# A change to a kernel

A Trainium2 kernel in raw Bass. Each change is traced through the code before it is run; then its result is given, and at the end why.

## The inputs

From the reference program:

~~~python
kernel_name = 'mk_sandwich_d1_jaxref_r8_0d89ff'
~~~

The reference program's inputs, by name, type and shape:

~~~text
L0_attn_x: float32 [16, 256, 128]
L0_attn_w_qkv: float32 [128, 384]
L0_attn_w_out: float32 [128, 128]
L0_attn_b_out: float32 [128]
L0_ffn_ln1_w: float32 [2, 128]
L0_ffn_ln1_b: float32 [2, 128]
L0_ffn_ln2_w: float32 [2, 128]
L0_ffn_ln2_b: float32 [2, 128]
L0_ffn_wq: float32 [2, 128, 128]
L0_ffn_wk: float32 [2, 128, 128]
L0_ffn_wv: float32 [2, 128, 128]
L0_ffn_wo: float32 [2, 128, 128]
L0_ffn_bq: float32 [2, 128]
L0_ffn_bk: float32 [2, 128]
L0_ffn_bv: float32 [2, 128]
L0_ffn_bo: float32 [2, 128]
L0_ffn_gate_w: float32 [2, 128, 8]
L0_ffn_gate_b: float32 [2, 8]
L0_ffn_e_w1: float32 [2, 8, 128, 512]
L0_ffn_e_b1: float32 [2, 8, 512]
L0_ffn_e_w2: float32 [2, 8, 512, 128]
L0_ffn_e_b2: float32 [2, 8, 128]
~~~

## The kernel

This version passes the check below. Parts that the changes do not touch are left out, as marked.

~~~python
from contextlib import ExitStack
import numpy as np
import concourse.bass as bass
from concourse import mybir
ALU = mybir.AluOpType
ACT = mybir.ActivationFunctionType
AX = mybir.AxisListType
F32 = mybir.dt.float32
BF16 = mybir.dt.bfloat16
I32 = mybir.dt.int32
P = 128
H = 16
HD = P // H
HG = 4
NG = H // HG
E = 8
TOP = 2
EPS = 1e-5
SCALE = float(HD) ** -0.5
MASKED = -1e30
TERM = [(0, 0), (0, 1), (0, 2), (1, 0), (1, 1), (2, 0)]
TERMS = len(TERM)
ROWS = TERMS * HD
SHIFT = P - 2
NPRE, NRSTD, NRES, NSPLIT = 4, 4, 14, 3
STACK_DMAS = TERMS
def need(eng, sem, value):
    if isinstance(value, int) and value <= 0:
        return
    eng.wait_ge(sem, value)
def build(nc, x_in, w_qk, w_v, w_o, b_qk, b_v, b_o, ln1, ln2, gate_w, gate_b, e_w1, e_b1, e_w2, e_b2, out):
    B, T, D = x_in.shape
    assert D == P and T == 2 * P and B % 2 == 0 and B >= 8
    L, _, _, DFF = e_w1.shape
    FC = DFF // P
    NT = B * 2
    pe, act, dve, pool, sp = nc.tensor, nc.scalar, nc.vector, nc.gpsimd, nc.sync
    with ExitStack() as ctx:
        def sb(name, shape, dt=F32):
            return ctx.enter_context(nc.sbuf_tensor(name, shape, dt))
        def sem(name):
            return ctx.enter_context(nc.semaphore(name))
        bank = [ctx.enter_context(nc.psum_tensor(f"bank{i}", [P, 512], F32)) for i in range(8)]
        max_bank, exp_bank = bank[0:2], bank[2:4]
        pv_bank, pre_bank, mid_bank, post_bank = bank[4:8]
        x_all = sb("x_all", [P, NT, P])
        f_all = sb("f_all", [P, NT, P])
        hT_all = sb("hT_all", [P, NT * P])
        wqk_s = sb("wqk_s", [P, 3, 2, P])
# ... lines 50 to 52 left out
        bv_s = sb("bv_s", [P, 3, P])
        bo_s = sb("bo_s", [P, 3, P])
        ln1_s = sb("ln1_s", [P, 3, 2])
        ln2_s = sb("ln2_s", [P, L, 2])
        gw_s = sb("gw_s", [P, L, E])
        gb_s = sb("gb_s", [P, L, E])
# ... lines 59 to 62 left out
        ident = sb("ident", [P, P])
# ... lines 64 to 68 left out
        pre_st = sb("pre_st", [P, 2, 6])
        pre_mv = sb("pre_mv", [P, 2, 2, 2])
        pre_r = sb("pre_r", [P, 2, 2])
        xn = sb("xn", [P, 2, 2, P])
        xT = sb("xT", [P, 2, T])
# ... lines 74 to 77 left out
        vaug = sb("vaug", [P, 2, 2, H, 32])
# ... lines 79 to 87 left out
        att = sb("att", [P, 2, 2, P])
        post_st = sb("post_st", [P, 2, 6])
        post_mv = sb("post_mv", [P, 2, 2, 2])
        post_r = sb("post_r", [P, 2, 2])
        st2 = sb("st2", [P, 2, 6])
        mv2 = sb("mv2", [P, 2, 2, 2])
        r2 = sb("r2", [P, 2, 2])
        hn = sb("hn", [P, 2, 2, P])
        hT = sb("hT", [P, 2, T])
        logits = sb("logits", [P, NT, E])
        hmean = sb("hmean", [P, B])
# ... lines 99 to 110 left out
        x_first, x_rest = sem("x_first"), sem("x_rest")
        small_ld = sem("small_ld")
        expert_ld = [sem("expert_ld0"), sem("expert_ld1")]
        pre_stats, pre_rstd, xn_ok = sem("pre_stats"), sem("pre_rstd"), sem("xn_ok")
        xT_ps, xT_sb, qk_ps, v_ps = sem("xT_ps"), sem("xT_sb"), sem("qk_ps"), sem("v_ps")
        qkf_sb, split, v_sb = sem("qkf_sb"), sem("split"), sem("v_sb")
# ... lines 117 to 119 left out
        maxT_ps, mT_sb = sem("maxT_ps"), sem("mT_sb")
        sT_ps, exp_done, sel_done, pv_ps, ot_sb = sem("sT_ps"), sem("exp_done"), sem("sel_done"), sem("pv_ps"), sem("ot_sb")
        o1_ps, attn_n, o2_ps, onT_sb, o3_ps = sem("o1_ps"), sem("attn_n"), sem("o2_ps"), sem("onT_sb"), sem("o3_ps")
        res, post_rstd = sem("res"), sem("post_rstd")
        hT_ps, hT_sb, hT_kept, lg_ps, lg_sb = sem("hT_ps"), sem("hT_sb"), sem("hT_kept"), sem("lg_ps"), sem("lg_sb")
# ... lines 125 to 127 left out
        cw_copied, cwT_ps, cwT_sb, b2_ps, b2_add = sem("cw_copied"), sem("cwT_ps"), sem("cwT_sb"), sem("b2_ps"), sem("b2_add")
        fin_v, fin_p, fin_n, fin_x, out_dma = sem("fin_v"), sem("fin_p"), sem("fin_n"), sem("fin_x"), sem("out_dma")
        SMALL = 12 * 16
# ... lines 131 to 133 left out
            def __init__(self, v, par, phase):
                self.v, self.par, self.phase = v, par, phase
                self.b = v - phase * B
        def item(step, d):
            n, par, phase, lo, hi = step
            if isinstance(n, int):
                v = n + d
                return Item(v, v % 2, v // B) if lo <= v < hi else None
            return Item(n + d, (par + d) % 2, phase)
        def group(step, k, lag):
            d, g = divmod(k - lag, NG)
            return item(step, d), g
        def run_steps(eng, slot, lo, hi):
            def peeled(a, b):
                for n in range(a, b):
                    for k in range(NG):
                        slot((n, n % 2, None, lo, hi), k)
# ... lines 151 to 160 left out
        def alone(eng):
            eng.sem_inc(waited, 1)
        def unit(i, g, u):
            return 12 * i.v + 3 * g + u + 1
        def stack_ready(i):
            return 8 * STACK_DMAS * (i.v + (2 if i.par == 0 else 1))
        def rows_ready(i, g):
            return 32 * i.v + 16 * (g // 2 + 1)
        def pe_max(i, g, u):
            p0 = HG * g
            if g == 0 and u == 0:
                pe.wait_ge(stack_dma[i.par], stack_ready(i))
            need(pe, max_done, unit(i, g, u) - 2)
            bk = max_bank[(g + u) % 2]
            q, k = stack[0:SHIFT, i.par, :, 0], stack[0:SHIFT, i.par, :, 1]
            if u == 0:
                o = bk[:].rearrange("p (h k) -> p h k", h=HG)
                nc.tensor.matmul(o, identb[:], maskneg[:], start=True, stop=False, skip_group_check=True)
                for h in range(HG):
                    m = nc.tensor.matmul(o[:, h], q[:, p0 + h, 0:P], k[:, p0 + h, 0:P],
                                         start=False, stop=True, skip_group_check=True)
            else:
                o = bk[:].rearrange("p (h k) -> p h k", h=2)
                nc.tensor.matmul(o[:, :, P:T], identb[:], maskneg[:, 0:2], start=True, stop=False,
                                 skip_group_check=True)
                for h in range(2):
                    hh = p0 + 2 * (u - 1) + h
                    m = nc.tensor.matmul(o[:, h], q[:, hh, P:T], k[:, hh, :],
                                         start=False, stop=True, skip_group_check=True)
            m.then_inc(max_ps, 1)
# ... lines 191 to 207 left out
        def pe_values(i, g, half):
            G = 4 * i.v + g
            if half == 0:
                need(pe, v_sb, i.v + 1)
                pe.wait_ge(sel_done, 2 * G + 2)
                need(pe, ot_sb, G)
            for h in range(2 * half, 2 * half + 2):
                head = HG * g + h
                o = pv_bank[32 * h:32 * h + 32, 0:T]
                nc.tensor.matmul(o, vaug[:, i.par, 0, head], prob0[:, g % 2, h], start=True, stop=False,
                                 skip_group_check=True)
                m = nc.tensor.matmul(o[:, P:T], vaug[:, i.par, 1, head], prob1[:, g % 2, h],
                                     start=False, stop=True, skip_group_check=True)
            if half == 1:
                m.then_inc(pv_ps, 1)
        def pe_max_T(i, g):
            G = 4 * i.v + g
            pe.wait_ge(negmax, 2 * G + 2)
            need(pe, mT_sb, G)
            o = mid_bank[0:2 * HG, 0:P].bitcast(BF16)
            for qb in range(2):
                m = nc.tensor.transpose(o[:, qb * P:(qb + 1) * P],
                                        mparts[:, g % 2, qb].rearrange("p a h -> p (a h)"), identb[:])
            m.then_inc(maxT_ps, 1)
        def pe_xT(i):
            pe.wait_ge(xn_ok, 2 * i.v + 2)
            need(pe, qkf_sb, 4 * i.v)
            for j in range(2):
                m = nc.tensor.transpose(pre_bank[:, j * P:(j + 1) * P], xn[:, i.par, j], ident[:])
            m.then_inc(xT_ps, 1)
        def pe_qk(i):
            pe.wait_ge(xT_sb, i.v + 1)
            for t in range(2):
                m = nc.tensor.matmul(pre_bank[:, t * T:(t + 1) * T], wqk_s[:, i.phase, t], xT[:, i.par],
                                     start=True, stop=True)
            m.then_inc(qk_ps, 1)
        def pe_v(i):
            need(pe, mT_sb, 4 * i.v - 2)
            for j in range(2):
                m = nc.tensor.matmul(mid_bank[:, j * P:(j + 1) * P], xT[:, i.par, j * P:(j + 1) * P],
                                     wv_s[:, i.phase], start=True, stop=True)
            m.then_inc(v_ps, 1)
        def pe_o1(i, qb):
            if qb == 0:
                pe.wait_ge(ot_sb, 4 * i.v + 4)
                need(pe, res, NRES * (i.v - 1) + 1)
                before = Item(i.v - 1, 1 - i.par, (i.v - 1) // B if isinstance(i.v, int) else i.phase)
                if before.phase > 0:
                    need(pe, hT_sb, before.v - B + 1)
            else:
                pe.wait_ge(attn_n, 4 * i.v + 2)
            for g in range(NG):
                m = nc.tensor.transpose(post_bank[:, g * P:(g + 1) * P], oT[:, i.par, g, qb * P:(qb + 1) * P],
                                        ident[:])
            m.then_inc(o1_ps, 1)
        def pe_o2(i):
            pe.wait_ge(attn_n, 4 * i.v + 4)
            for qb in range(2):
                m = nc.tensor.transpose(post_bank[:, qb * P:(qb + 1) * P], on[:, i.par, qb], ident[:])
            m.then_inc(o2_ps, 1)
        def pe_o3(i):
            pe.wait_ge(onT_sb, i.v + 1)
            for qb in range(2):
                m = nc.tensor.matmul(post_bank[:, qb * P:(qb + 1) * P], onT[:, i.par, qb * P:(qb + 1) * P],
                                     wo_s[:, i.phase], start=True, stop=True)
            m.then_inc(o3_ps, 1)
        def pe_hT(i):
            pe.wait_ge(res, NRES * i.v + NRES)
            for j in range(2):
                m = nc.tensor.transpose(post_bank[:, j * P:(j + 1) * P], hn[:, i.par, j], ident[:])
            m.then_inc(hT_ps, 1)
        def pe_logits(i):
            pe.wait_ge(hT_sb, i.v - B + 1)
            at = 4 * i.v + 11
            pe.wait_ge(mT_sb, min(at, 8 * B) if isinstance(at, int) else at)
            for j in range(2):
                m = nc.tensor.matmul(mid_bank[:, j * E:(j + 1) * E], hT[:, i.par, j * P:(j + 1) * P],
                                     gw_s[:, 0], start=True, stop=True)
            m.then_inc(lg_ps, 1)
        def pe_slot(step, k):
            cur, nxt, nxt2, old, older = (item(step, d) for d in (0, 1, 2, -1, -2))
            (ie, ge), (iv, gv), (im, gm) = group(step, k, 2), group(step, k, 3), group(step, k, 1)
            if cur:
                pe_max(cur, k, 0)
            if ie:
                pe_scores(ie, ge, 0)
            if k == 0 and nxt:
                pe_qk(nxt)
            if k == 3 and old:
                pe_o1(old, 0)
            if im:
                if k == 3 and nxt:
                    pe.wait_ge(v_sb, nxt.v + 1)
                if k == 0 and im.phase == 1:
                    need(pe, lg_sb, im.v - B - 1)
                pe_max_T(im, gm)
            if cur:
                pe_max(cur, k, 1)
            if ie:
                pe_scores(ie, ge, 1)
            if iv:
                pe_values(iv, gv, 0)
            if k == 0 and older:
                pe_o2(older)
            if k == 2 and older and older.phase > 0:
                pe_hT(older)
            if cur:
                pe_max(cur, k, 2)
            if ie:
                pe_scores(ie, ge, 2)
            if iv:
                pe_values(iv, gv, 1)
            if k == 0 and older:
                pe_o3(older)
            if k == 2 and nxt:
                pe_v(nxt)
            if k == 3 and nxt2:
                pe_xT(nxt2)
            if k == 3 and older and older.phase == 1:
                pe_logits(older)
            if k == 3 and old:
                pe_o1(old, 1)
        def act_exp(i, g, u):
            act.wait_ge(sT_ps, unit(i, g, u))
            if u == 0:
                need(act, pv_ps, 4 * i.v + g - 1)
            bk = exp_bank[(g + u) % 2]
            if u == 0:
                o, s = prob1[:, g % 2].rearrange("p h q -> p (h q)"), bk[:]
            else:
                o, s = prob0[:, g % 2, 2 * u - 2:2 * u].rearrange("p h q -> p (h q)"), bk[:]
            nc.scalar.activation(o, s, ACT.Exp, scale=SCALE).then_inc(exp_done, 1)
        def act_oT(i, g):
            act.wait_ge(pv_ps, 4 * i.v + g + 1)
            if g == 0:
                need(act, o1_ps, 2 * (i.v - 2) + 2)
            nc.scalar.copy(oT[:, i.par, g], pv_bank[:, 0:T]).then_inc(ot_sb, 1)
        def act_qk(i, t):
            if t == 0:
                act.wait_ge(qk_ps, i.v + 1)
                need(act, split, NSPLIT * (i.v - 1) + 1)
                need(act, stack_dma[i.par], stack_ready(i) - 16 * STACK_DMAS)
            for o in (qkf[:, t], parts[:, i.par, t, 0]):
                nc.scalar.activation(o, pre_bank[:, t * T:(t + 1) * T], ACT.Identity,
                                     bias=bqk_s[:, i.phase, t:t + 1]).then_inc(qkf_sb, 1)
        def act_part(i):
            act.wait_ge(split, NSPLIT * i.v + 1)
            nc.scalar.copy(parts[:, i.par, :, 1], rest[:]).then_inc(split, 1)
        def act_slot(step, k):
# ... lines 357 to 368 left out
            if k == 0 and older:
                act.wait_ge(o2_ps, older.v + 1)
                need(act, o3_ps, older.v - 1)
                nc.scalar.copy(onT[:, older.par], post_bank[:, 0:T]).then_inc(onT_sb, 1)
            if ie:
                act_exp(ie, ge, 2)
            if k == 0 and nxt:
                act_qk(nxt, 1)
            if k == 3 and nxt2:
                act.wait_ge(xT_ps, nxt2.v + 1)
                need(act, v_ps, nxt2.v - 1)
                nc.scalar.activation(xT[:, nxt2.par], pre_bank[:, 0:T], ACT.Identity,
                                     scale=ln1_s[:, nxt2.phase, 0:1], bias=ln1_s[:, nxt2.phase, 1:2])\
                  .then_inc(xT_sb, 1)
            if k == 2 and older and older.phase > 0:
                act.wait_ge(hT_ps, older.v - B + 1)
                need(act, hT_kept, older.v - B - 1)
                if older.phase == 1:
                    need(act, lg_ps, older.v - B - 1)
                else:
                    need(act, lg_sb, older.v - B - 1)
                nc.scalar.activation(hT[:, older.par], post_bank[:, 0:T], ACT.Identity,
                                     scale=ln2_s[:, older.phase - 1, 0:1], bias=ln2_s[:, older.phase - 1, 1:2])\
                  .then_inc(hT_sb, 1)
        def dve_reduce(i, g, u):
            dve.wait_ge(max_ps, unit(i, g, u))
            if u == 0:
                need(dve, negmax, 2 * (4 * i.v + g) - 2)
            bk = max_bank[(g + u) % 2]
            if u == 0:
                o, s = negm[:, g % 2, 0], bk[:].rearrange("p (h k) -> p h k", h=HG)
            else:
                o, s = negm[:, g % 2, 1, 2 * u - 2:2 * u], bk[:].rearrange("p (h k) -> p h k", h=2)
            nc.vector.tensor_reduce(o, s, AX.X, ALU.max, negate=True).then_inc(max_done, 1)
        def dve_split_max(i, g):
            G = 4 * i.v + g
            dve.wait_ge(max_done, unit(i, g, 2))
            need(dve, maxT_ps, G - 1)
            nc.vector.tensor_copy(mparts[:, g % 2, :, 0], negm[:, g % 2]).then_inc(negmax, 1)
            dve.wait_ge(negmax, 2 * G + 1)
            nc.vector.tensor_tensor(mparts[:, g % 2, :, 1], negm[:, g % 2], mparts[:, g % 2, :, 0],
                                    ALU.subtract).then_inc(negmax, 1)
        def dve_mT(i, g):
            dve.wait_ge(maxT_ps, 4 * i.v + g + 1)
            need(dve, row_dma[g % 2], rows_ready(i, g) - 16)
            nc.vector.tensor_copy(mT[:, g % 2], mid_bank[0:2 * HG, 0:P].bitcast(BF16)).then_inc(mT_sb, 1)
        def dve_norm(i, qb):
            dve.wait_ge(o1_ps, 2 * i.v + qb + 1)
            o = post_bank[:].rearrange("p (h c) -> p h c", c=32)
            need(dve, o2_ps, i.v - 1)
            nc.vector.reciprocal(rden[:, qb], o[:, :, HD]).then_inc(attn_n, 1)
            dve.wait_ge(attn_n, 4 * i.v + 2 * qb + 1)
            nc.vector.tensor_tensor(on[:, i.par, qb].rearrange("p (h d) -> p h d", d=HD), o[:, :, 0:HD],
                                    rden[:, qb].unsqueeze(2).to_broadcast([P, H, HD]),
                                    ALU.mult).then_inc(attn_n, 1)
        def dve_stats(src, st, mv, s, base):
            need(dve, s, base)
            alone(dve)
            for j in range(2):
                nc.vector.bn_stats(st[:, j], src[j]).then_inc(s, 1)
            dve.wait_ge(s, base + 2)
            alone(dve)
            for j in range(2):
                nc.vector.bn_aggr(mv[:, j], st[:, j]).then_inc(s, 1)
        def tiles(t, i):
            return [t[:, bass.ds(2 * i.b + j, 1), :].rearrange("p a d -> p (a d)") for j in range(2)]
        def pair(t, i):
            return t[:, bass.ds(2 * i.b, 2), :]
        def dve_normal(dst, src, mv, r, s, last=1):
            for j in range(2):
                nc.vector.tensor_scalar(dst[j], src[j], mv[:, j, 0:1], r[:, j:j + 1],
                                        ALU.subtract, ALU.mult).then_inc(s, last if j else 1)
        def dve_residual(i):
            base = NRES * i.v
            dve.wait_ge(o3_ps, i.v + 1)
            nc.vector.tensor_tensor(att[:, i.par], post_bank[:, 0:T].rearrange("p (j d) -> p j d", j=2),
                                    bo_s[:, i.phase:i.phase + 1].to_broadcast([P, 2, P]),
                                    ALU.add).then_inc(res, 1)
            dve.wait_ge(res, base + 1)
            if i.phase > 0:
                nc.vector.tensor_tensor(pair(f_all, i), pair(f_all, i), att[:, i.par], ALU.add).then_inc(res, 1)
            src = tiles(f_all, i) if i.phase > 0 else [att[:, i.par, j] for j in range(2)]
            need(dve, post_rstd, NRSTD * (i.v - 2) + 2)
            dve_stats(src, post_st, post_mv[:, i.par], res, base + (2 if i.phase > 0 else 1))
        def dve_after(i):
            base = NRES * i.v
            dve.wait_ge(post_rstd, NRSTD * i.v + (2 if i.phase == 0 else NRSTD))
            if i.phase > 0:
                need(dve, hT_ps, i.v - B - 1)
                dve_normal([hn[:, i.par, j] for j in range(2)], tiles(f_all, i), post_mv[:, i.par],
                           post_r[:, i.par], res, NRES - 7)
                return
            att_j = [att[:, i.par, j] for j in range(2)]
            dve_normal(att_j, att_j, post_mv[:, i.par], post_r[:, i.par], res)
            dve.wait_ge(res, base + 7)
            nc.vector.tensor_tensor(pair(x_all, i), pair(x_all, i), att[:, i.par], ALU.add).then_inc(res, 1)
            need(dve, post_rstd, NRSTD * (i.v - 2) + 4)
            dve_stats(tiles(x_all, i), st2, mv2[:, i.par], res, base + 8)
        def dve_slot(step, k):
            cur, nxt, nxt2, old, older, oldest = (item(step, d) for d in (0, 1, 2, -1, -2, -3))
            im, gm = group(step, k, 1)
            if k == 3 and nxt:
                dve.wait_ge(v_ps, nxt.v + 1)
                need(dve, pv_ps, 4 * (nxt.v - 2) + 4)
                for j in range(2):
                    m = nc.vector.tensor_tensor(
                        vaug[:, nxt.par, j, :, 0:HD],
                        mid_bank[:, j * P:(j + 1) * P].rearrange("p (h d) -> p h d", h=H),
                        bv_s[:, nxt.phase].rearrange("p (h d) -> p h d", h=H), ALU.add)
                m.then_inc(v_sb, 1)
            if k == 0 and oldest and oldest.phase == 1:
                dve.wait_ge(lg_ps, oldest.v - B + 1)
                nc.vector.tensor_tensor(pair(logits, oldest),
                                        mid_bank[:, 0:2 * E].rearrange("p (j e) -> p j e", j=2),
                                        gb_s[:, 0:1].to_broadcast([P, 2, E]), ALU.add).then_inc(lg_sb, 1)
            if k == 0 and older:
                dve_norm(older, 1)
            if k == 3 and older and older.phase == 2:
                dve.wait_ge(hT_sb, older.v - B + 1)
                nc.vector.tensor_reduce(hmean[:, bass.ds(older.b, 1)], hT[:, older.par], AX.X,
                                        ALU.add).then_inc(lg_sb, 1)
            if cur:
                dve_reduce(cur, k, 0)
            if im:
                dve_mT(im, gm)
            if cur:
                dve_reduce(cur, k, 1)
            if k == 2 and older:
                dve_after(older)
            if k == 3 and nxt2:
                dve.wait_ge(pre_rstd, 2 * nxt2.v + 2)
                need(dve, xT_ps, nxt2.v - 1)
                dve_normal([xn[:, nxt2.par, j] for j in range(2)],
                           tiles(x_all if nxt2.phase == 0 else f_all, nxt2), pre_mv[:, nxt2.par],
                           pre_r[:, nxt2.par], xn_ok)
            if k == 1 and older:
                dve_residual(older)
            if k == 3 and old:
                dve_norm(old, 0)
            if cur:
                dve_reduce(cur, k, 2)
                dve_split_max(cur, k)
            if k == 3 and older and older.phase == 0:
                dve.wait_ge(post_rstd, NRSTD * older.v + NRSTD)
                dve_normal(tiles(f_all, older), tiles(x_all, older), mv2[:, older.par], r2[:, older.par], res)
            if k == 1 and nxt2:
                if nxt2.phase == 0:
                    dve.wait_ge(*((x_first, 16) if isinstance(nxt2.v, int) and nxt2.v < 4 else (x_rest, 16)))
                elif nxt2.phase == 1:
                    dve.wait_ge(res, NRES * (nxt2.v - B) + NRES)
                elif isinstance(nxt2.v, int) and nxt2.b == 0:
                    dve.wait_ge(b2_add, B)
                need(dve, pre_rstd, 2 * (nxt2.v - 2) + 2)
                dve_stats(tiles(x_all if nxt2.phase == 0 else f_all, nxt2), pre_st, pre_mv[:, nxt2.par],
                          pre_stats, NPRE * nxt2.v)
        def pool_rstd(mv, r, s, base, last=1):
            alone(pool)
            nc.gpsimd.tensor_scalar(r, mv[:, :, 1], EPS, None, ALU.add).then_inc(s, 1)
            pool.wait_ge(s, base + 1)
            nc.gpsimd.tensor_tensor(r, r, power[:], ALU.pow).then_inc(s, last)
        def pool_select(i, g, u):
            pool.wait_ge(exp_done, unit(i, g, 2 * u))
            alone(pool)
            t = prob1[:, g % 2] if u == 0 else prob0[:, g % 2, :, 0:P]
            nc.gpsimd.affine_select(out=t, in_=t, compare_op=ALU.is_ge, fill=0.0, base=0,
                                    pattern=[[0, HG], [1, P]], channel_multiplier=-1).then_inc(sel_done, 1)
        def pool_rest(i):
            base = NSPLIT * i.v
            pool.wait_ge(qkf_sb, 4 * i.v + 4)
            need(pool, split, base)
            alone(pool)
            nc.gpsimd.tensor_tensor(rest[:], qkf[:], parts[:, i.par, :, 0], ALU.subtract).then_inc(split, 1)
        def pool_part(i):
            pool.wait_ge(split, NSPLIT * i.v + 2)
            alone(pool)
            nc.gpsimd.tensor_tensor(parts[:, i.par, :, 2], rest[:], parts[:, i.par, :, 1],
                                    ALU.subtract).then_inc(split, 1)
        def pool_slot(step, k):
            nxt, nxt2, older = (item(step, d) for d in (1, 2, -2))
            ie, ge = group(step, k, 2)
            if k == 2 and nxt2:
                pool.wait_ge(pre_stats, NPRE * nxt2.v + 4)
                need(pool, xn_ok, 2 * (nxt2.v - 2) + 2)
                pool_rstd(pre_mv[:, nxt2.par], pre_r[:, nxt2.par], pre_rstd, 2 * nxt2.v)
            if k == 2 and older:
                pool.wait_ge(res, NRES * older.v + (5 if older.phase == 0 else 6))
                pool_rstd(post_mv[:, older.par], post_r[:, older.par], post_rstd, NRSTD * older.v,
                          1 if older.phase == 0 else NRSTD - 1)
            if k == 3 and older and older.phase == 0:
                pool.wait_ge(res, NRES * older.v + 12)
                pool_rstd(mv2[:, older.par], r2[:, older.par], post_rstd, NRSTD * older.v + 2)
            if ie:
                pool_select(ie, ge, 0)
                pool_select(ie, ge, 1)
            if k == 0 and nxt:
                pool_rest(nxt)
            if k == 1 and nxt:
                pool_part(nxt)
            if k == 3 and older and older.phase > 0:
                pool.wait_ge(hT_sb, older.v - B + 1)
                nc.gpsimd.tensor_copy(hT_all[:, bass.ds(older.b * T, T)], hT[:, older.par]).then_inc(hT_kept, 1)
        def sp_stack(i):
            sp.wait_ge(split, NSPLIT * i.v + NSPLIT)
            need(sp, sT_ps, 12 * (i.v - 2) + 12)
            alone(sp)
            qk = parts[:, i.par].rearrange("p w a t -> p (w a) t")
            for t, (a, b) in enumerate(TERM):
                sp.dma_start(stack[t * HD:(t + 1) * HD, i.par].rearrange("p h w t -> p (h w) t"),
                             qk[:, a:b + 4:b + 3 - a]).then_inc(stack_dma[i.par], 16)
        def sp_slot(step, k):
            nxt = item(step, 1)
            im, gm = group(step, k, 1)
            if im:
                sp.wait_ge(mT_sb, 4 * im.v + gm + 1)
                alone(sp)
                need(sp, sT_ps, 12 * (im.v - 2) + 3 * gm + 3)
                alone(sp)
                sp.dma_start(stack[SHIFT:P, im.par, HG * gm:HG * (gm + 1), 0],
                             mT[:, gm % 2, :]).then_inc(row_dma[gm % 2], 16)
            if k == 2 and nxt:
                sp_stack(nxt)
        block = ctx.enter_context(nc.Block())
        RUNS = [(0, 2 * B), (2 * B, 3 * B)]
        G0 = 19
        def dve_gate(layer):
            n = [G0 * layer]
            if layer == 0:
                dve.wait_ge(lg_sb, B)
                N, lg = NT, logits[:]
            else:
                N = B
                dve.wait_ge(lg_sb, 2 * B)
                spread = gtmp[:, 0, 0:B]
                nc.vector.tensor_tensor(spread, hmean[:].unsqueeze(2).to_broadcast([P, B, E]),
                                        gw_s[:, 1:2].to_broadcast([P, B, E]), ALU.mult).then_inc(gate_p, 1)
                dve.wait_ge(gate_p, 2)
                lg = logits[:, 0:B]
                nc.vector.scalar_tensor_tensor(out=lg, in0=pre_bank[:, 0:B * E].rearrange("p (b e) -> p b e", e=E),
                                               scalar=1.0 / T, in1=gb_s[:, 1:2].to_broadcast([P, B, E]),
                                               op0=ALU.mult, op1=ALU.add).then_inc(gate_p, 1)
                dve.wait_ge(gate_p, 3)
            def step(ins):
                n[0] += 1
                ins.then_inc(gate_v, 1)
                dve.wait_ge(gate_v, n[0])
            def wide(i):
                return gsm[:, i, 0:N].unsqueeze(2).to_broadcast([P, N, E])
# ... lines 616 to 641 left out
        def act_gate(layer):
            act.wait_ge(gate_v, G0 * layer + 12)
            N = NT if layer == 0 else B
            nc.scalar.activation(gsm[:, 5, 0:N], gsm[:, 4, 0:N], ACT.Exp).then_inc(gate_a, 1)
        def pe_gate():
            pe.wait_ge(gate_p, 1)
            nc.tensor.matmul(pre_bank[:, 0:B * E], ones[:], gtmp[:, 0, 0:B].rearrange("p b e -> p (b e)"),
                             start=True, stop=True).then_inc(gate_p, 1)
        JOBS = (E, TOP)
        def jobs(layer, b):
            return B * E * layer + JOBS[layer] * b
        def pe_hidden(layer, b, e):
            j = jobs(layer, b) + e
            if layer == 1:
                pe.wait_ge(w1_got, j - B * E + 1)
            need(pe, gelu_done, FC * (j - 1))
            for c in range(FC):
                w = (w1_s, w1_job)[layer][:, e, c * P:(c + 1) * P]
                m = nc.tensor.matmul(bank[2 * (e % 2) + c // 2][:, (c % 2) * T:(c % 2 + 1) * T],
                                     w, hT_all[:, bass.ds(b * T, T)], start=True, stop=True)
                if c % 2:
                    m.then_inc(h_ps, 1)
        def pe_output(layer, b, e):
            j = jobs(layer, b) + e
            if layer == 1:
                pe.wait_ge(w2_got, j - B * E + 1)
            pe.wait_ge(gelu_done, FC * j + FC)
            need(pe, acc, 2 * (j - 1))
            for t in range(2):
                for c in range(FC):
                    m = nc.tensor.matmul(bank[4 + e % 2][:, t * P:(t + 1) * P],
                                         hid[:, e % 2, c, t * P:(t + 1) * P], (w2_s, w2_job)[layer][:, e, c],
                                         start=(c == 0), stop=(c == FC - 1))
            m.then_inc(y_ps, 1)
# ... lines 676 to 728 left out
        def dve_expert_w1(b, r):
            e = nc.vector.value_load(chosen[0:1, r, bass.ds(b, 1)], min_val=0, max_val=E - 1)
            need(dve, h_ps, 2 * jobs(1, b - 1) + 2 * r + 2 if not isinstance(b, int) or b > 0 else 0)
            alone(dve)
            nc.vector.tensor_copy(w1_job[:, r:r + 1], w1_s[:, bass.ds(e, 1)]).then_inc(w1_got, 1)
            return e
        def dve_expert_w2(b, r, e):
            need(dve, y_ps, jobs(1, b - 1) + r + 1 if not isinstance(b, int) or b > 0 else 0)
            alone(dve)
            nc.vector.tensor_copy(w2_job[:, r:r + 1], w2_s[:, bass.ds(e, 1)])
            nc.vector.tensor_copy(b1_job[:, r:r + 1], b1_s[:, 1, bass.ds(e, 1)]).then_inc(w2_got, 1)
# ... lines 740 to 742 left out
                def weights(t):
                    at = 2 * b + t if layer == 0 else b
                    return cw[:, bass.ds(at, 1), :].rearrange("p a e -> p (a e)")
# ... lines 746 to 827 left out
            def load_experts(l):
                act.dma_start(w1_s[:], e_w1[l].rearrange("e d f -> d e f")).then_inc(expert_ld[l], 16)
                act.dma_start(w2_s[:].rearrange("p e c d -> p (e c) d"),
                              e_w2[l].rearrange("e (c p) d -> p (e c) d", p=P)).then_inc(expert_ld[l], 16)
# ... lines 832 to 841 left out
        def _(_):
            nc.vector.memset(stack[:, :, :, 1], 1.0).then_inc(vconst_ok, 1)
            nc.vector.memset(vaug[:], 0.0).then_inc(vconst_ok, 1)
            dve.wait_ge(vconst_ok, 2)
            nc.vector.memset(vaug[:, :, :, :, HD:HD + 1], 1.0).then_inc(vconst_ok, 1)
            nc.vector.memset(ones[:], 1.0).then_inc(vconst_ok, 1)
            dve.wait_ge(small_ld, SMALL)
# ... lines 849 to 853 left out
            dve_experts(1)
            dve.wait_ge(b2_add, 2 * B)
            def final(n):
                for par in range(2):
                    i = Item(n + par, par, 0)
                    dve_stats(tiles(f_all, i), st2, mv2[:, par], fin_v, 4 * i.v)
                for par in range(2):
                    i = Item(n + par, par, 0)
                    dve.wait_ge(fin_p, 2 * i.v + 2)
                    dve_normal([hn[:, par, j] for j in range(2)], tiles(f_all, i), mv2[:, par], r2[:, par], fin_n)
                    dve.wait_ge(fin_n, 2 * i.v + 2)
                    nc.vector.tensor_tensor(pair(x_all, i), pair(x_all, i), hn[:, par], ALU.add).then_inc(fin_x, 1)
            with dve.Fori(0, B - 1, 2) as n:
                final(n)
        @block.tensor
        def _(_):
            pe.wait_ge(const_ok, 7)
            pe.wait_ge(vconst_ok, 4)
            pe.wait_ge(small_ld, SMALL)
            run_steps(pe, pe_slot, *RUNS[0])
            pe_experts(0)
            run_steps(pe, pe_slot, *RUNS[1])
            pe_gate()
            pe_experts(1)
def kernel(**inputs):
# ... lines 879 to 884 left out
    def by_feature(w):
        return w.reshape(-1, H, HD).transpose(0, 2, 1).reshape(w.shape)
    def rows(vectors):
        return np.stack(vectors)
    def columns(vectors):
        return np.stack(vectors, axis=-1)
# ... lines 891 to 914 left out
    args = [nc.dram_tensor(k, v.shape, mybir.dt.from_np(v.dtype), kind="ExternalInput").ap()
            for k, v in arrays.items()]
    out = nc.dram_tensor("out", x.shape, F32, kind="ExternalOutput").ap()
# ... lines 918 to 921 left out
~~~

## The check

Each version is built for the chip and then run in the instruction-level simulator with its race detector on. The run must end, and the outputs must be finite and agree with the reference within bounds. A version can fail by a data race, a semaphore race, a deadlock, NaN or inf, wrong values, a read of memory that it has not written, or a refusal by the build. The simulator fills memory that was never written with NaN and refuses most reads of bytes that still belong to an earlier tile.

## Change 1, to the kernel above

~~~diff
--- before.py
+++ after.py
@@ -43,6 +43,7 @@
         bank = [ctx.enter_context(nc.psum_tensor(f"bank{i}", [P, 512], F32)) for i in range(8)]
         max_bank, exp_bank = bank[0:2], bank[2:4]
         pv_bank, pre_bank, mid_bank, post_bank = bank[4:8]
+        v_bank, lg_bank = post_bank[:, 0:T], post_bank[:, T:T + 2 * E]
         x_all = sb("x_all", [P, NT, P])
         f_all = sb("f_all", [P, NT, P])
         hT_all = sb("hT_all", [P, NT * P])
@@ -237,23 +238,21 @@
             m.then_inc(xT_ps, 1)
         def pe_qk(i):
             pe.wait_ge(xT_sb, i.v + 1)
+            if i.v - 4 >= B if isinstance(i.v, int) else i.phase > 0:
+                pe.wait_ge(hT_sb, i.v - 4 - B + 1)
             for t in range(2):
                 m = nc.tensor.matmul(pre_bank[:, t * T:(t + 1) * T], wqk_s[:, i.phase, t], xT[:, i.par],
                                      start=True, stop=True)
             m.then_inc(qk_ps, 1)
         def pe_v(i):
-            need(pe, mT_sb, 4 * i.v - 2)
             for j in range(2):
-                m = nc.tensor.matmul(mid_bank[:, j * P:(j + 1) * P], xT[:, i.par, j * P:(j + 1) * P],
+                m = nc.tensor.matmul(v_bank[:, j * P:(j + 1) * P], xT[:, i.par, j * P:(j + 1) * P],
                                      wv_s[:, i.phase], start=True, stop=True)
             m.then_inc(v_ps, 1)
         def pe_o1(i, qb):
             if qb == 0:
                 pe.wait_ge(ot_sb, 4 * i.v + 4)
                 need(pe, res, NRES * (i.v - 1) + 1)
-                before = Item(i.v - 1, 1 - i.par, (i.v - 1) // B if isinstance(i.v, int) else i.phase)
-                if before.phase > 0:
-                    need(pe, hT_sb, before.v - B + 1)
             else:
                 pe.wait_ge(attn_n, 4 * i.v + 2)
             for g in range(NG):
@@ -273,19 +272,20 @@
             m.then_inc(o3_ps, 1)
         def pe_hT(i):
             pe.wait_ge(res, NRES * i.v + NRES)
+            end = (2 if i.v < 2 * B else 3) * B if isinstance(i.v, int) else None
+            pe.wait_ge(qkf_sb, 4 * (min(i.v + 4, end) if end else i.v + 4))
             for j in range(2):
-                m = nc.tensor.transpose(post_bank[:, j * P:(j + 1) * P], hn[:, i.par, j], ident[:])
+                m = nc.tensor.transpose(pre_bank[:, T + j * P:T + (j + 1) * P], hn[:, i.par, j], ident[:])
             m.then_inc(hT_ps, 1)
         def pe_logits(i):
             pe.wait_ge(hT_sb, i.v - B + 1)
-            at = 4 * i.v + 11
-            pe.wait_ge(mT_sb, min(at, 8 * B) if isinstance(at, int) else at)
+            need(pe, lg_sb, i.v - B)
             for j in range(2):
-                m = nc.tensor.matmul(mid_bank[:, j * E:(j + 1) * E], hT[:, i.par, j * P:(j + 1) * P],
+                m = nc.tensor.matmul(lg_bank[:, j * E:(j + 1) * E], hT[:, i.par, j * P:(j + 1) * P],
                                      gw_s[:, 0], start=True, stop=True)
             m.then_inc(lg_ps, 1)
         def pe_slot(step, k):
-            cur, nxt, nxt2, old, older = (item(step, d) for d in (0, 1, 2, -1, -2))
+            cur, nxt, nxt2, old, older, oldest = (item(step, d) for d in (0, 1, 2, -1, -2, -3))
             (ie, ge), (iv, gv), (im, gm) = group(step, k, 2), group(step, k, 3), group(step, k, 1)
             if cur:
                 pe_max(cur, k, 0)
@@ -294,12 +294,12 @@
             if k == 0 and nxt:
                 pe_qk(nxt)
             if k == 3 and old:
+                if nxt:
+                    pe.wait_ge(v_sb, nxt.v + 1)
+                if oldest and oldest.phase == 1:
+                    pe.wait_ge(lg_sb, oldest.v - B + 1)
                 pe_o1(old, 0)
             if im:
-                if k == 3 and nxt:
-                    pe.wait_ge(v_sb, nxt.v + 1)
-                if k == 0 and im.phase == 1:
-                    need(pe, lg_sb, im.v - B - 1)
                 pe_max_T(im, gm)
             if cur:
                 pe_max(cur, k, 1)
@@ -309,7 +309,7 @@
                 pe_values(iv, gv, 0)
             if k == 0 and older:
                 pe_o2(older)
-            if k == 2 and older and older.phase > 0:
+            if k == 3 and older and older.phase > 0:
                 pe_hT(older)
             if cur:
                 pe_max(cur, k, 2)
@@ -319,12 +319,16 @@
                 pe_values(iv, gv, 1)
             if k == 0 and older:
                 pe_o3(older)
-            if k == 2 and nxt:
+            if k == 1 and older and (nxt or oldest and oldest.phase == 1):
+                pe.wait_ge(res, NRES * older.v + 1)
+            if k == 1 and oldest and oldest.phase == 1:
+                pe_logits(oldest)
+            if k == 1 and nxt:
                 pe_v(nxt)
+            if k == 3 and older and older.phase > 0 and nxt2:
+                pe.wait_ge(hT_sb, older.v - B + 1)
             if k == 3 and nxt2:
                 pe_xT(nxt2)
-            if k == 3 and older and older.phase == 1:
-                pe_logits(older)
             if k == 3 and old:
                 pe_o1(old, 1)
         def act_exp(i, g, u):
@@ -374,22 +378,22 @@
                 act_exp(ie, ge, 2)
             if k == 0 and nxt:
                 act_qk(nxt, 1)
+            if k == 3 and older and older.phase > 0:
+                act.wait_ge(hT_ps, older.v - B + 1)
+                need(act, hT_kept, older.v - B - 1)
+                if older.phase == 1:
+                    need(act, lg_ps, older.v - B - 1)
+                else:
+                    need(act, lg_sb, older.v - B - 1)
+                nc.scalar.activation(hT[:, older.par], pre_bank[:, T:2 * T], ACT.Identity,
+                                     scale=ln2_s[:, older.phase - 1, 0:1], bias=ln2_s[:, older.phase - 1, 1:2])\
+                  .then_inc(hT_sb, 1)
             if k == 3 and nxt2:
                 act.wait_ge(xT_ps, nxt2.v + 1)
                 need(act, v_ps, nxt2.v - 1)
                 nc.scalar.activation(xT[:, nxt2.par], pre_bank[:, 0:T], ACT.Identity,
                                      scale=ln1_s[:, nxt2.phase, 0:1], bias=ln1_s[:, nxt2.phase, 1:2])\
                   .then_inc(xT_sb, 1)
-            if k == 2 and older and older.phase > 0:
-                act.wait_ge(hT_ps, older.v - B + 1)
-                need(act, hT_kept, older.v - B - 1)
-                if older.phase == 1:
-                    need(act, lg_ps, older.v - B - 1)
-                else:
-                    need(act, lg_sb, older.v - B - 1)
-                nc.scalar.activation(hT[:, older.par], post_bank[:, 0:T], ACT.Identity,
-                                     scale=ln2_s[:, older.phase - 1, 0:1], bias=ln2_s[:, older.phase - 1, 1:2])\
-                  .then_inc(hT_sb, 1)
         def dve_reduce(i, g, u):
             dve.wait_ge(max_ps, unit(i, g, u))
             if u == 0:
@@ -421,11 +425,12 @@
             nc.vector.tensor_tensor(on[:, i.par, qb].rearrange("p (h d) -> p h d", d=HD), o[:, :, 0:HD],
                                     rden[:, qb].unsqueeze(2).to_broadcast([P, H, HD]),
                                     ALU.mult).then_inc(attn_n, 1)
-        def dve_stats(src, st, mv, s, base):
+        def dve_stats(src, st, s, base):
             need(dve, s, base)
             alone(dve)
             for j in range(2):
                 nc.vector.bn_stats(st[:, j], src[j]).then_inc(s, 1)
+        def dve_moments(st, mv, s, base):
             dve.wait_ge(s, base + 2)
             alone(dve)
             for j in range(2):
@@ -444,83 +449,104 @@
             nc.vector.tensor_tensor(att[:, i.par], post_bank[:, 0:T].rearrange("p (j d) -> p j d", j=2),
                                     bo_s[:, i.phase:i.phase + 1].to_broadcast([P, 2, P]),
                                     ALU.add).then_inc(res, 1)
-            dve.wait_ge(res, base + 1)
             if i.phase > 0:
+                dve.wait_ge(res, base + 1)
                 nc.vector.tensor_tensor(pair(f_all, i), pair(f_all, i), att[:, i.par], ALU.add).then_inc(res, 1)
+        def summed(i):
+            return NRES * i.v + (2 if i.phase > 0 else 1)
+        def dve_residual_stats(i):
             src = tiles(f_all, i) if i.phase > 0 else [att[:, i.par, j] for j in range(2)]
+            dve_stats(src, post_st, res, summed(i))
+        def dve_residual_moments(i):
             need(dve, post_rstd, NRSTD * (i.v - 2) + 2)
-            dve_stats(src, post_st, post_mv[:, i.par], res, base + (2 if i.phase > 0 else 1))
-        def dve_after(i):
-            base = NRES * i.v
+            dve_moments(post_st, post_mv[:, i.par], res, summed(i))
+        def dve_normalise(i):
             dve.wait_ge(post_rstd, NRSTD * i.v + (2 if i.phase == 0 else NRSTD))
             if i.phase > 0:
                 need(dve, hT_ps, i.v - B - 1)
                 dve_normal([hn[:, i.par, j] for j in range(2)], tiles(f_all, i), post_mv[:, i.par],
                            post_r[:, i.par], res, NRES - 7)
-                return
-            att_j = [att[:, i.par, j] for j in range(2)]
-            dve_normal(att_j, att_j, post_mv[:, i.par], post_r[:, i.par], res)
-            dve.wait_ge(res, base + 7)
+            else:
+                att_j = [att[:, i.par, j] for j in range(2)]
+                dve_normal(att_j, att_j, post_mv[:, i.par], post_r[:, i.par], res)
+        def dve_x(i):
+            dve.wait_ge(res, NRES * i.v + 7)
             nc.vector.tensor_tensor(pair(x_all, i), pair(x_all, i), att[:, i.par], ALU.add).then_inc(res, 1)
-            need(dve, post_rstd, NRSTD * (i.v - 2) + 4)
-            dve_stats(tiles(x_all, i), st2, mv2[:, i.par], res, base + 8)
+        def dve_f(i):
+            dve.wait_ge(post_rstd, NRSTD * i.v + NRSTD)
+            dve_normal(tiles(f_all, i), tiles(x_all, i), mv2[:, i.par], r2[:, i.par], res)
+        def dve_values(i):
+            dve.wait_ge(v_ps, i.v + 1)
+            need(dve, pv_ps, 4 * (i.v - 2) + 4)
+            for j in range(2):
+                m = nc.vector.tensor_tensor(vaug[:, i.par, j, :, 0:HD],
+                                            v_bank[:, j * P:(j + 1) * P].rearrange("p (h d) -> p h d", h=H),
+                                            bv_s[:, i.phase].rearrange("p (h d) -> p h d", h=H), ALU.add)
+            m.then_inc(v_sb, 1)
+        def dve_logits(i):
+            dve.wait_ge(lg_ps, i.v - B + 1)
+            nc.vector.tensor_tensor(pair(logits, i), lg_bank.rearrange("p (j e) -> p j e", j=2),
+                                    gb_s[:, 0:1].to_broadcast([P, 2, E]), ALU.add).then_inc(lg_sb, 1)
+        def dve_mean(i):
+            dve.wait_ge(hT_sb, i.v - B + 1)
+            nc.vector.tensor_reduce(hmean[:, bass.ds(i.b, 1)], hT[:, i.par], AX.X, ALU.add).then_inc(lg_sb, 1)
+        def dve_input(i):
+            if i.phase == 0:
+                dve.wait_ge(*((x_first, 16) if isinstance(i.v, int) and i.v < 4 else (x_rest, 16)))
+            elif i.phase == 1:
+                dve.wait_ge(res, NRES * (i.v - B) + NRES)
+            elif isinstance(i.v, int) and i.b == 0:
+                dve.wait_ge(b2_add, B)
+            return tiles(x_all if i.phase == 0 else f_all, i)
         def dve_slot(step, k):
             cur, nxt, nxt2, old, older, oldest = (item(step, d) for d in (0, 1, 2, -1, -2, -3))
             im, gm = group(step, k, 1)
-            if k == 3 and nxt:
-                dve.wait_ge(v_ps, nxt.v + 1)
-                need(dve, pv_ps, 4 * (nxt.v - 2) + 4)
-                for j in range(2):
-                    m = nc.vector.tensor_tensor(
-                        vaug[:, nxt.par, j, :, 0:HD],
-                        mid_bank[:, j * P:(j + 1) * P].rearrange("p (h d) -> p h d", h=H),
-                        bv_s[:, nxt.phase].rearrange("p (h d) -> p h d", h=H), ALU.add)
-                m.then_inc(v_sb, 1)
-            if k == 0 and oldest and oldest.phase == 1:
-                dve.wait_ge(lg_ps, oldest.v - B + 1)
-                nc.vector.tensor_tensor(pair(logits, oldest),
-                                        mid_bank[:, 0:2 * E].rearrange("p (j e) -> p j e", j=2),
-                                        gb_s[:, 0:1].to_broadcast([P, 2, E]), ALU.add).then_inc(lg_sb, 1)
-            if k == 0 and older:
-                dve_norm(older, 1)
-            if k == 3 and older and older.phase == 2:
-                dve.wait_ge(hT_sb, older.v - B + 1)
-                nc.vector.tensor_reduce(hmean[:, bass.ds(older.b, 1)], hT[:, older.par], AX.X,
-                                        ALU.add).then_inc(lg_sb, 1)
             if cur:
                 dve_reduce(cur, k, 0)
             if im:
                 dve_mT(im, gm)
-            if cur:
-                dve_reduce(cur, k, 1)
-            if k == 2 and older:
-                dve_after(older)
+            if k == 0 and older:
+                dve_norm(older, 1)
+            if k == 1 and older:
+                dve_residual(older)
+            if k == 2 and nxt2:
+                need(dve, pre_rstd, 2 * (nxt2.v - 2) + 2)
+                dve_moments(pre_st, pre_mv[:, nxt2.par], pre_stats, NPRE * nxt2.v)
             if k == 3 and nxt2:
                 dve.wait_ge(pre_rstd, 2 * nxt2.v + 2)
                 need(dve, xT_ps, nxt2.v - 1)
-                dve_normal([xn[:, nxt2.par, j] for j in range(2)],
-                           tiles(x_all if nxt2.phase == 0 else f_all, nxt2), pre_mv[:, nxt2.par],
-                           pre_r[:, nxt2.par], xn_ok)
+                dve_normal([xn[:, nxt2.par, j] for j in range(2)], tiles(x_all if nxt2.phase == 0 else f_all, nxt2),
+                           pre_mv[:, nxt2.par], pre_r[:, nxt2.par], xn_ok)
+            if cur:
+                dve_reduce(cur, k, 1)
             if k == 1 and older:
-                dve_residual(older)
+                dve_residual_stats(older)
+            if k == 2 and older:
+                dve_normalise(older)
+            if k == 3 and older and older.phase == 0:
+                dve_stats(tiles(x_all, older), st2, res, NRES * older.v + 8)
             if k == 3 and old:
                 dve_norm(old, 0)
+            if k == 0 and oldest and oldest.phase == 2:
+                dve_mean(oldest)
             if cur:
                 dve_reduce(cur, k, 2)
                 dve_split_max(cur, k)
+            if k == 0 and oldest and oldest.phase == 0:
+                dve_f(oldest)
+            if k == 2 and nxt:
+                dve_values(nxt)
+            if k == 2 and oldest and oldest.phase == 1:
+                dve_logits(oldest)
+            if k == 1 and older:
+                dve_residual_moments(older)
+            if k == 1 and nxt2:
+                dve_stats(dve_input(nxt2), pre_st, pre_stats, NPRE * nxt2.v)
+            if k == 2 and older and older.phase == 0:
+                dve_x(older)
             if k == 3 and older and older.phase == 0:
-                dve.wait_ge(post_rstd, NRSTD * older.v + NRSTD)
-                dve_normal(tiles(f_all, older), tiles(x_all, older), mv2[:, older.par], r2[:, older.par], res)
-            if k == 1 and nxt2:
-                if nxt2.phase == 0:
-                    dve.wait_ge(*((x_first, 16) if isinstance(nxt2.v, int) and nxt2.v < 4 else (x_rest, 16)))
-                elif nxt2.phase == 1:
-                    dve.wait_ge(res, NRES * (nxt2.v - B) + NRES)
-                elif isinstance(nxt2.v, int) and nxt2.b == 0:
-                    dve.wait_ge(b2_add, B)
-                need(dve, pre_rstd, 2 * (nxt2.v - 2) + 2)
-                dve_stats(tiles(x_all if nxt2.phase == 0 else f_all, nxt2), pre_st, pre_mv[:, nxt2.par],
-                          pre_stats, NPRE * nxt2.v)
+                need(dve, post_rstd, NRSTD * (older.v - 2) + 4)
+                dve_moments(st2, mv2[:, older.par], res, NRES * older.v + 8)
         def pool_rstd(mv, r, s, base, last=1):
             alone(pool)
             nc.gpsimd.tensor_scalar(r, mv[:, :, 1], EPS, None, ALU.add).then_inc(s, 1)
@@ -544,29 +570,30 @@
             nc.gpsimd.tensor_tensor(parts[:, i.par, :, 2], rest[:], parts[:, i.par, :, 1],
                                     ALU.subtract).then_inc(split, 1)
         def pool_slot(step, k):
-            nxt, nxt2, older = (item(step, d) for d in (1, 2, -2))
+            nxt, nxt2, older, oldest = (item(step, d) for d in (1, 2, -2, -3))
             ie, ge = group(step, k, 2)
+            if k == 2 and older:
+                pool.wait_ge(res, summed(older) + 4)
+                pool_rstd(post_mv[:, older.par], post_r[:, older.par], post_rstd, NRSTD * older.v,
+                          1 if older.phase == 0 else NRSTD - 1)
+            if k == 0 and oldest and oldest.phase == 0:
+                pool.wait_ge(res, NRES * oldest.v + 12)
+                pool_rstd(mv2[:, oldest.par], r2[:, oldest.par], post_rstd, NRSTD * oldest.v + 2)
+            if ie:
+                pool_select(ie, ge, 0)
             if k == 2 and nxt2:
                 pool.wait_ge(pre_stats, NPRE * nxt2.v + 4)
                 need(pool, xn_ok, 2 * (nxt2.v - 2) + 2)
                 pool_rstd(pre_mv[:, nxt2.par], pre_r[:, nxt2.par], pre_rstd, 2 * nxt2.v)
-            if k == 2 and older:
-                pool.wait_ge(res, NRES * older.v + (5 if older.phase == 0 else 6))
-                pool_rstd(post_mv[:, older.par], post_r[:, older.par], post_rstd, NRSTD * older.v,
-                          1 if older.phase == 0 else NRSTD - 1)
-            if k == 3 and older and older.phase == 0:
-                pool.wait_ge(res, NRES * older.v + 12)
-                pool_rstd(mv2[:, older.par], r2[:, older.par], post_rstd, NRSTD * older.v + 2)
             if ie:
-                pool_select(ie, ge, 0)
                 pool_select(ie, ge, 1)
             if k == 0 and nxt:
                 pool_rest(nxt)
             if k == 1 and nxt:
                 pool_part(nxt)
-            if k == 3 and older and older.phase > 0:
-                pool.wait_ge(hT_sb, older.v - B + 1)
-                nc.gpsimd.tensor_copy(hT_all[:, bass.ds(older.b * T, T)], hT[:, older.par]).then_inc(hT_kept, 1)
+            if k == 0 and oldest and oldest.phase > 0:
+                pool.wait_ge(hT_sb, oldest.v - B + 1)
+                nc.gpsimd.tensor_copy(hT_all[:, bass.ds(oldest.b * T, T)], hT[:, oldest.par]).then_inc(hT_kept, 1)
         def sp_stack(i):
             sp.wait_ge(split, NSPLIT * i.v + NSPLIT)
             need(sp, sT_ps, 12 * (i.v - 2) + 12)
@@ -856,7 +883,8 @@
             def final(n):
                 for par in range(2):
                     i = Item(n + par, par, 0)
-                    dve_stats(tiles(f_all, i), st2, mv2[:, par], fin_v, 4 * i.v)
+                    dve_stats(tiles(f_all, i), st2, fin_v, 4 * i.v)
+                    dve_moments(st2, mv2[:, par], fin_v, 4 * i.v)
                 for par in range(2):
                     i = Item(n + par, par, 0)
                     dve.wait_ge(fin_p, 2 * i.v + 2)
~~~

### Trace

1. The diff in order.
   - New views of bank 7: `v_bank` is `post_bank` columns 0:256, `lg_bank` is columns 256:272.
   - `pe_qk`: added `hT_sb` wait. `pe_v`: output to `v_bank`, `mT_sb` wait removed. `pe_o1`: `hT_sb` wait removed.
   - `pe_hT`: output to `pre_bank` 256:512, new `qkf_sb` wait, slot k=2 becomes k=3. `pe_logits`: output to `lg_bank`, `lg_sb` wait, moved to k=1 on `oldest`.
   - `pe_slot`: `v_sb`/`lg_sb` waits before `pe_o1(old, 0)`, a `res` wait before logits and `pe_v` at k=1, an `hT_sb` wait before `pe_xT`.
   - `act_slot`: the hT copy moves to k=3, before xT.
   - DVE: `dve_stats` split into stats and moments; residual, normalise, x, f, values, logits and mean become separate calls in new places.
   - Pool: rstd order changed; the second rstd and the `hT_all` copy move to `oldest` at k=0. `final` calls both halves.

2. Operands. `post_bank[:, 0:T]` is an AP, sliced and rearranged as before. The matmul outputs are fp32, 128 or 8 columns, inside one 2 KiB bank. `summed` is defined before `pool_slot` runs. No SBUF is added.

3. Count of `res` in phase 0. Residual gives 1, stats 3, moments 5, `dve_normal` 7, `dve_x` 8, stats 10, moments 12, `dve_f` 14. Phase above 0: 1, 2, stats 4, moments 6, then 1 + (14-7) = 14. `dve_f(oldest)` is issued at k=0 and `dve_residual(older)` at k=1, so item v-1 reaches 14v before item v adds its first. The increments are all DVE's. Pool's `summed(older) + 4` equals 5 or 6, the old constants.

4. Count of `post_rstd`. Item v: 4v+1, 4v+2 at slot v+2 k=2; 4v+3, 4v+4 at slot v+3 k=0; item v+1 starts at slot v+3 k=2. It stays monotone. `dve_f(v)` waits for 4v+4 at slot v+3 k=0; Pool's copy of that work waits only for `res` 14v+12, given by DVE at the end of slot v+2 k=3. No cycle.

5. Scratch reuse. `pre_st`: stats at k=1, moments at k=2, next stats preceded by `need(dve, s, base)`. `st2`: both at k=3. `post_st`: both at k=1. `mv2[par]` is rewritten after `post_rstd` 4(v-2)+4, and its other reader, `dve_f(v-2)` at slot v+1, is covered by DVE's waits for `res` before the moments at slot v+2 k=3. `r2[par]` is rewritten after `res` 14v+12, beyond `dve_f(v-2)`. These close.

6. Can `pe_v` overwrite `post_bank` while it is read? Middle trip n=10, k=1: `older`=8, `nxt`=11. DVE's last read of bank 7 for item 8 is the first residual add, and PE waits `res` ≥ 14·8+1. ACT's onT read preceded o3 through `onT_sb`. The write follows both.
   First trips: `older` is absent for n=-1, 0, 1, so no `res` wait. `pe_v(1)` at n=0 follows `dve_values(0)` at n=-1 k=2. PE has by then passed `pe_max(0,0,2)`, needing `max_done` ≥ 3-2=1, produced by `dve_reduce(0,0,0)`, later in DVE's FIFO than values(0). For n=1, larger `max_done` values do the same.

7. Can `pe_o1(old, 0)` overwrite values or logits? It waits `v_sb` ≥ nxt.v+1 and `lg_sb` ≥ oldest.v-B+1. DVE gives both at k=2. `dve_values` waits `pv_ps` 4(nxt-2)+4 = 4n, raised by `pe_values(item n-1, g=3)` at PE k=2; PE reaches it without needing values(nxt). No cycle.
   PE writes logits before values, then leaves bank 7 alone until k=3, so DVE reading at k=2 after `v_ps` meets no PE write. With no `nxt`, `lg_ps` covers it.

8. Last trips, hi=2B. At n=hi+1, `old` is absent; PE waits `res` for item hi-1, then logits(hi-2). At n=hi+2, logits(hi-1) needs `lg_sb` ≥ B-1, meaning logits(hi-2) was read. `oldest` at n=hi+2 was already required by the old k=0 logits, and `peeled` runs every k, so k=1 and k=2 are visited. The gate then waits `lg_sb` ≥ B.

9. Is `pre_bank` safe for hT? In an upper phase (v=n-2), `qkf_sb` ≥ 4(n+2) means ACT has finished reading QK of items through n+1. `min(..., end)` limits this to 4·2B or 4·3B at the tail, reachable. After hT, `pe.wait_ge(hT_sb, ...)` stands before `pe_xT`, so ACT's read and that write are apart. Next `pe_qk` waits `xT_sb`, issued on ACT after hT. Its added wait names item n-3, finished in slot n-1.
   When `nxt2` is absent, the next `pe_hT` follows a `pe_o3` that waited `onT_sb`; ACT produced that after its earlier hT read. Ordered.

10. Does the hT wait deadlock? PE waits `res` 14v+14 at k=3; DVE issues normalise at k=2 after Pool's rstd, which needs k=1 moments. PE's later `hT_sb` wait comes after scores u=2 and values half 1, so ACT can pass exp 2 and any oT of that slot. ACT's hT needs `hT_kept` v-B-1, supplied by Pool at slot n-1 k=0, and `lg_ps`/`lg_sb` v-B-1, supplied in slot n-1 at k=1 or k=0. All earlier.

11. DVE at k=3 against PE: `dve_mT` waits for `pe_max_T`, now behind o1's new waits, all from DVE k=2. `dve_norm(old, 0)` precedes reduce 2; PE's `pe_o1(old, 1)` comes last. At k=0, norm(older,1) sits behind mT, whose transpose PE issues before o2. Both progress.

12. `mid_bank` now holds only the max transposes in these slots, guarded by `mT_sb` ≥ G. `xT` for `pe_v` is ordered by `pe_qk`'s `xT_sb`. `vaug` reuse keeps its `pv_ps` wait. `hT[par]` rewrites wait for the readers of v-2 as step 10 shows. `hn` keeps `hT_ps`.

13. Dynamic loops: lines 151-160 are left out. In the loop every item gets the same phase, so `oldest` must lie in it. The old phase 1 logits already needed that of n-3; for phases 0 and 2 the bound is unseen, which leaves a small risk. Expert use of banks 6 and 7 is also partly unseen; the first item of run 1 waits `b2_add` ≥ B before it feeds anything to PE.

14. Weighing. No printed line leaves a race, a count error or a cycle. The riskiest new access is `pe_v` into `post_bank`; `pe.wait_ge(res, NRES * older.v + 1)` closes it, and in the first slots the `max_done` waits do. The forecast is a pass, with the unseen loop bounds as the main doubt.

Verdict before the run: it passes the check (chance of passing: 80 in 100).

### Result

The version passed the check.

## Why change 1 passed

A near version failed with a data race:

~~~text
PsumBankConflict: PSUM bank conflict (core 0): PE WRITE(bank7) and the earlier DVE READ(bank7) both use PSUM bank 7, partitions 0-31, and nothing orders them: the earlier instruction is DVE instruction #1523 and engine PE is only synchronized with DVE instructions through #1522.
Prior Instruction I-6894 : DVE TensorTensor wait:S[lg_ps]>=15 out=[dt.float32@logits_set+224:[[256, 128], [1, 16]]] in=[dt.float32@bank7_set+256:[[512, 128], [1, 16]], dt.float32@gb_s_set:[[16, 128], [0, 2], [1, 8]]] op=AluOpType.add  update:S[lg_sb]++1
[cut]
~~~

From that version to this one:

~~~diff
--- before.py
+++ after.py
@@ -280,4 +280,5 @@
         def pe_logits(i):
             pe.wait_ge(hT_sb, i.v - B + 1)
+            need(pe, lg_sb, i.v - B)
             for j in range(2):
                 m = nc.tensor.matmul(lg_bank[:, j * E:(j + 1) * E], hT[:, i.par, j * P:(j + 1) * P],
~~~

The easiest place to break was the end of the first run, where `pe_logits(oldest)` reuses columns 256:272 of bank 7. While `old` exists, `pe.wait_ge(lg_sb, oldest.v - B + 1)` before `pe_o1(old, 0)` orders PE behind the DVE read.

At n=2B+1 there is no `old`, so that wait is skipped. At n=2B+2 there is no `older`, so the `res` wait at k=1 is skipped too. What PE still holds is `pe_hT` of item 2B-1, which waited for `res` at 14v+14. That is reached by the last operation of `dve_normalise`, and the next DVE instruction is `dve_logits` of item 2B-2.

The near version's message fits: PE is synchronized through #1522, and DVE #1523 waits `lg_ps` ≥ 15. It writes `logits_set+224`, which is 16·14, batch index 14. The partition step of 256 in the same pattern is `NT * E` = 16·B, so B is 16 and this is item 2B-2. The PE writer is cut off, but the only line that differs is a wait in `pe_logits`, and the next bank 7 write that PE issues after that `pe_hT` is the logits matmul of item 2B-1.

`need(pe, lg_sb, i.v - B)` asks for B-1, the count that this read raises. The code fixes the missing order. The Trainium skill's PSUM page adds the rule that PE and DVE must be kept apart by bank and quadrant, not address.

The trace in hindsight. The forecast was right. Step 8 decided it: "logits(hi-1) needs `lg_sb` ≥ B-1, meaning logits(hi-2) was read", which recounts correctly as (2B-1)-B. Step 8 did not say that `pe_hT` leaves PE exactly one DVE instruction short without that wait, and step 14 ranked `pe_v` as the riskiest access instead. Step 13 rested on the unprinted loop bounds and expert code. The simulator pass settles those doubts for the simulated run; nothing was run on a chip.

To carry over. When a PSUM view moves into a shared bank of a software pipeline, walk the drain slots where neighbouring items are absent and check that some wait, its own or an earlier one, still orders each write after the last read. Guards attached to `old` or `older` vanish there.
